# A change to a kernel

A Trainium2 kernel in raw Bass. Each change is traced through the code before it is run; then its result is given, and at the end why.

## The inputs

The reference program's inputs, by name, type and shape:

~~~text
x: float32 [16, 128, 512]
ctx_2048: float32 [16, 128, 512]
L0_xattn_w: float32 [512]
L0_xattn_u: float32 [512]
L0_ffn_gate_w: float32 [8, 512]
L0_ffn_expert_gate_w: float32 [8, 256, 512]
L0_ffn_expert_up_w: float32 [8, 256, 512]
L0_ffn_expert_down_w: float32 [8, 512, 256]
L0_ffn_shared_gate_w: float32 [1024, 512]
L0_ffn_shared_up_w: float32 [1024, 512]
L0_ffn_shared_down_w: float32 [512, 1024]
L0_ffn_shared_expert_gate_w: float32 [1, 512]
~~~

## The kernel

This version passes the check below. Parts that the changes do not touch are left out, as marked.

~~~python
from contextlib import ExitStack
import concourse.bass as bass
from concourse import mybir
F32, F16, I32, U32 = mybir.dt.float32, mybir.dt.float16, mybir.dt.int32, mybir.dt.uint32
ALU, ACT, AX = mybir.AluOpType, mybir.ActivationFunctionType, mybir.AxisListType
ds = bass.ds
P = 128
B, T, H = 16, 128, 512
E, IE, IS, TOPK = 8, 256, 1024, 2
HC = H // P
IC = IE // P
SU = IS // IE
NSLOT = (TOPK * B * T + E * (P - 1)) // P
GUW, DW = HC * 2 * IE, IC * H
UW = GUW + DW
LAG = 2
NX = LAG + 1
NB = 6
SPLIT0 = 1
XS = 1024.0
EPS = 1e-5
RN = E + 1
SHARED, ROUTER = E, E + 1
S_GU, S_D, TANH, KAPPA, YINV = range(5)
HI_LO = [(0, 0), (0, 1), (1, 0)]
WKV0 = E * UW
SH0 = WKV0 + 4 * 2 * H
N_EXP = SU * B
GATHERS = NB
RESULTS = 4
PADS = B * T
LISTS = E * B
XW = H + E
LW = 8
TOP_STEPS, GATE_STEPS, NORM_STEPS, SCALE_STEPS = 3, 1, 3, 10
CONSTS_FIRST, CONSTS, WKVC = 9, 19, 6
LIST_STEPS, ZEROS, PROBS = 5, 8, 4
PART = B - 3
WAIT_STEPS = 5
def wait_from(eng, sem, value):
    if not (isinstance(value, int) and value <= 0):
        eng.wait_ge(sem, value)
def span(ap, start, n):
    return ap[:, start:start + n] if isinstance(start, int) else ap[:, ds(start, n)]
def rows(dram, t):
    return dram[t * P:(t + 1) * P, :] if isinstance(t, int) else dram[ds(t * P, P), :]
SQUARED_IN = [2] + list(range(3, 2 * E - 2, 2))
def squares_of(i):
    return SQUARED_IN.index(i) if i in SQUARED_IN else None
def turns(turn, first=0):
    for i in range(first, B):
        turn(i, None if i < LAG else i - LAG, squares_of(i), squares_of(i - 1), squares_of(i - 2),
             0 if i == SQUARED_IN[0] + 2 else squares_of(i - 3) or None)
class Link:
    def __init__(self, eng, sem):
        self.eng, self.sem, self.n = eng, sem, 0
    def __call__(self, ins):
        self.n += 1
        ins.then_inc(self.sem, 1)
        self.eng.wait_ge(self.sem, self.n)
def build(nc, x, ctx_t, wu, wr, wgu, wd, out):
    ctx = ExitStack()
    with ctx:
        def sb(name, shape, dt=F32):
            return ctx.enter_context(nc.sbuf_tensor(name, shape, dt))
        def bank(name):
            return ctx.enter_context(nc.psum_tensor(name, [P, 512], F32))
        def sems(names):
            return [ctx.enter_context(nc.semaphore(n)) for n in names.split()]
        xn_dram = nc.dram_tensor("xn_rows", (B * T + P, XW), F32).ap()
        ids_dram = nc.dram_tensor("lists", ((LISTS + 1) * P, LW), I32).ap()
# ... lines 72 to 75 left out
        xb, cb = sb("xb", [P, NB * XW]), sb("cb", [P, 2 * H])
        kb, yb, xnb = sb("kb", [P, H]), sb("yb", [P, H]), sb("xnb", [P, H])
# ... lines 78 to 80 left out
        hb = [sb(f"hb{i}", [P, IE]) for i in range(2)]
        hx = [sb(f"hx{i}", [P, 2 * IE], F16) for i in range(2)]
        junk = sb("junk", [P, GUW // 2], mybir.dt.bfloat16)
        ident, ones = sb("ident", [P, P]), sb("ones", [P, P])
        all16, tri16 = sb("all16", [P, P], F16), sb("tri16", [P, P], F16)
        wkvc, wu_sb = sb("wkvc", [P, 8, HC]), sb("wu_sb", [P, 2 * HC])
        wr_raw, wr_hl = sb("wr_raw", [P, HC * RN]), sb("wr_hl", [P, 2, HC * RN], F16)
        st6, mv, nrm = sb("st6", [P, 2, 6]), sb("mv", [P, 2, 2]), sb("nrm", [P, 2, 4])
        mhalf, warm = sb("mhalf", [P, 1]), sb("warm", [P, 1])
        ssq, ssqe = sb("ssq", [P, 2 * SU]), sb("ssqe", [P, 4])
        scw, scf, sci = sb("scw", [P, 2]), sb("scf", [P, 10]), sb("sci", [P, 9], I32)
        scl = sb("scl", [P, (E + 2) * 5])
        lga, mxa, ix8 = sb("lga", [P, B * RN]), sb("mxa", [P, B * 8]), sb("ix8", [P, 8], U32)
        sg = sb("sg", [P, 1])
        chosen = sb("chosen", [P, TOPK])
        gate = sb("gate", [P, B])
        ones2, mask, pos2 = sb("ones2", [P, TOPK, E]), sb("mask", [P, E], F16), sb("pos2", [P, TOPK, E])
        starts, counts, pos = sb("starts", [P, E]), sb("counts", [P, E]), sb("pos", [P, E])
        posf = sb("posf", [P, TOPK])
# ... lines 100 to 105 left out
        def taken(n, at=[0]):
            at[0] += n
            return cb[:, at[0] - n:at[0]]
# ... lines 109 to 117 left out
        KT, YT, XT, LG = bank("KT"), bank("YT"), bank("XT"), bank("LG")
        GU = [bank("GU0"), bank("GU1")]
        HT, DN = bank("HT"), bank("DN")
        small_ld, x_ld, c_ld, e_ld = sems("small_ld x_ld c_ld e_ld")
        sh_ld = sems("sh_ld0 sh_ld1 sh_ld2 sh_ld3")
        sh_gu_hi, sh_gu_lo, sh_d_hi, sh_d_ws, sh_d_lo = sems("sh_gu_hi sh_gu_lo sh_d_hi sh_d_ws sh_d_lo")
        xn_st, out_st = sems("xn_st out_st")
        added, waits_rdy = sems("added0 added1 added2 added3"), sems("waits_rdy")[0]
        consts, tables, tables_act = sems("consts tables tables_act")
        stat1, agg1, norm1, k_rdy, k_t, kp1, exps, v1, v2 = sems(
            "stat1 agg1 norm1 k_rdy k_t kp1 exps v1 v2")
        scans, nd, rcp, ymul, y_rdy, y_t, x1_rdy, stat2, agg2, norm2 = sems(
            "scans nd rcp ymul y_rdy y_t x1_rdy stat2 agg2 norm2")
        xn_rdy, xn_t, x_hi, x_lo, logits, lg_rdy, gate_tanh, top, gated = sems(
            "xn_rdy xn_t x_hi x_lo logits lg_rdy gate_tanh top gated")
        gu, tanh, a1, h_rdy, h_t, h_hi, h_lo, dn, dn_free = sems("gu tanh a1 h_rdy h_t h_hi h_lo dn dn_free")
        sq, sq_sum, sq_red, exponents, scale_step, w_hi, w_ws, w_lo = sems(
            "sq sq_sum sq_red exponents scale_step w_hi w_ws w_lo")
        masked, ranked, listed, scattered, probs_st, weighed, rt, rt_exp, rt_tiles, rt_pos, pads_rdy, may_add = sems(
            "masked ranked listed scattered probs_st weighed rt rt_exp rt_tiles rt_pos pads_rdy may_add")
        ids_zero, ids_zst, ids_ld, ids_f, ids_t, ids_rdy = sems("ids_zero ids_zst ids_ld ids_f ids_t ids_rdy")
        gather = sems("gather0 gather1 gather2 gather3 gather4 gather5")
        g_t, g_hi, g_lo, wr_lo, last_lo, half_rdy, waited = sems("g_t g_hi g_lo wr_lo last_lo half_rdy waited")
        def wkv(t, r, n=1):
            if isinstance(t, int):
                return wall[:, WKV0 + ((t % 2) * 4 + r) * H:WKV0 + ((t % 2) * 4 + r + n) * H]
            return wall[:, ds((t % 2) * (4 * H) + (WKV0 + r * H), n * H)]
        def wkv_chunk(t, r, c):
            off = WKV0 + r * H + c * T
            if isinstance(t, int):
                return wall[:, (t % 2) * 4 * H + off:(t % 2) * 4 * H + off + T]
            return wall[:, ds((t % 2) * (4 * H) + off, T)]
        def part(buf, t):
            return buf[:, (t % 2) * H:(t % 2 + 1) * H] if isinstance(t, int) else buf[:, ds((t % 2) * H, H)]
        def xrow(t):
            return span(xb, (t % NB) * XW, H)
        def xt_row(t, lo):
            return span(xt, (t % NX) * (2 * H) + lo * H, H)
        def split(base, off, n):
            return wall16[:, 2 * base + off:2 * base + off + n] if isinstance(base, int) \
                else wall16[:, ds(base * 2 + off, n)]
        def gate_up(base, lo, c, n=1):
            return split(base, lo * GUW + c * 2 * IE, n * 2 * IE)
        def down(base, lo, c, n=1):
            return split(base, 2 * GUW + lo * DW + c * H, n * H)
        def scale(row, k):
            return span(scl, row * 5 + k, 1)
        def sh_base(s):
            return SH0 + s * UW
        def plain(eng, n):
            if not isinstance(n, int):
                eng.sem_inc(waited, 1)
        block = ctx.enter_context(nc.Block())
        @block.sync
        def _(sp):
            def load_x(t):
                wait_from(sp, out_st, (t - (NB - 1)) * 16)
                wait_from(sp, x_ld, t * 16)
                if t == 3:
                    sp.wait_ge(ids_zst, ZEROS * 16)
                sp.dma_start(xrow(t), rows(x, t)).then_inc(x_ld, 16)
            def load_ctx(t):
                wait_from(sp, y_rdy, t - 1)
                wait_from(sp, c_ld, t * 16)
                sp.dma_start(part(cb, t), rows(ctx_t, t)).then_inc(c_ld, 16)
            def store_xn(t):
                sp.wait_ge(xn_rdy, t + 1)
                sp.dma_start(rows(xn_dram, t)[:, 0:H], xnb[:]).then_inc(xn_st, 16)
            def store_sum(j):
                sp.wait_ge(dn_free, j + 1)
                wait_from(sp, out_st, j * 16)
                sp.dma_start(rows(out, j), xrow(j)).then_inc(out_st, 16)
            def store_probs(k, first, last):
                sp.wait_ge(rt, PROBS * (k + 1))
                sp.dma_start(xn_dram[first * P:last * P, H:XW].rearrange("(t p) e -> p t e", p=P),
                             r_d[:, first * E:last * E].rearrange("p (t e) -> p t e", e=E)).then_inc(probs_st, 16)
            def load_expert(e):
                base = (e + 1) * UW
                wait_from(sp, e_ld, e * 32)
                if e >= 2:
                    sp.wait_ge(sh_gu_lo, SU)
                    sp.wait_ge(sh_d_lo, SU)
                src = (wgu[e], wd[e]) if isinstance(e, int) else tuple(
                    w[ds(e, 1), :, :].rearrange("a p n -> (a p) n") for w in (wgu, wd))
                sp.dma_start(span(wall, base, GUW), src[0]).then_inc(e_ld, 16)
                sp.dma_start(span(wall, base + GUW, DW), src[1]).then_inc(e_ld, 16)
# ... lines 204 to 217 left out
            for r in range(RESULTS):
                sp.dma_start(out[PADS + r * P:PADS + (r + 1) * P, :], zeros).then_inc(ids_zst, 16)
            sp.dma_start(ids_tiles[0:LISTS, :], pad_rows.bitcast(I32)).then_inc(ids_zst, 16)
            sp.dma_start(ids_tiles[LISTS:LISTS + 1, :], pad_rows[0:1, :].bitcast(I32)).then_inc(ids_zst, 16)
            load_expert(0)
            def turn(i, j, sq_e, hi_e, ws_e, lo_e):
# ... lines 224 to 230 left out
                    store_xn(i - 1)
                if j is not None and j > 0:
                    store_sum(j - 1)
                if i + 3 < B:
                    load_x(i + 3)
                if i == B - 1:
                    store_probs(0, 0, PART)
            turns(turn)
            sp.wait_ge(y_rdy, B)
            load_expert(E - 1)
            store_xn(B - 1)
            store_sum(B - LAG - 1)
            store_probs(1, PART, B)
            for j in range(B - LAG, B - 1):
                store_sum(j)
            store_sum(B - 1)
            sp.wait_ge(waits_rdy, WAIT_STEPS)
            for j in range(1, NSLOT):
                for r in range(min(j, RESULTS)):
# ... lines 250 to 261 left out
        def _(pool):
# ... lines 263 to 265 left out
            link(pool.affine_select(out=ident[:], in_=ident[:], compare_op=ALU.not_equal, fill=1.0,
                                    base=0, pattern=[[-1, P]], channel_multiplier=1))
            link(pool.iota(decay[:], [[0, HC], [1, T]], base=0, channel_multiplier=0,
                           allow_small_or_imprecise_dtypes=True))
            for buf in (ssqe, ssq, scf, sci):
                link(pool.memset(buf[:], 0))
            link(pool.memset(mhalf[:], -0.5))
            assert link.n == CONSTS_FIRST
            def other_consts():
                link(pool.memset(all16[:], 1.0))
                link(pool.affine_select(out=tri16[:], in_=all16[:], compare_op=ALU.is_gt, fill=0.0,
                                        base=0, pattern=[[1, P]], channel_multiplier=-1))
                link(pool.iota(toki[:], [[P, B], [0, LW]], base=0, channel_multiplier=1))
                for buf, pattern, channel in ((iota8, [[1, E]], 0), (iotaj, [[1, NSLOT]], 0), (iotap, [[0, 1]], 1),
                                              (starts, [[B * T, E]], 0), (counts, [[B * T, E]], 0),
                                              (own_pads, [[0, (NSLOT + 1) // RESULTS], [P, RESULTS]], 0)):
                    link(pool.iota(buf[:], pattern, base=0, channel_multiplier=channel,
                                   allow_small_or_imprecise_dtypes=True))
                link(pool.iota(less_r[:], [[-1, RESULTS], [0, NSLOT]], base=RESULTS - 1, channel_multiplier=0,
                               allow_small_or_imprecise_dtypes=True))
                assert link.n == CONSTS
                pool.memset(zeros, 0.0).then_inc(ids_zero, 1)
                pool.iota(pad_rows.bitcast(I32), [[1, P], [0, LW]], base=PADS, channel_multiplier=0).then_inc(ids_zero, 1)
            def norm(t, k, stats_rdy, steps, used):
                pool.wait_ge(stats_rdy, t + 1)
                wait_from(pool, used, t)
                nc.gpsimd.tensor_scalar(nrm[:, k, 0:1], mv[:, k, 1:2], EPS, None, ALU.add).then_inc(steps, 1)
                pool.wait_ge(steps, t * NORM_STEPS + 1)
                nc.gpsimd.tensor_tensor(nrm[:, k, 2:3], nrm[:, k, 0:1], mhalf[:], ALU.pow).then_inc(steps, 1)
                pool.wait_ge(steps, t * NORM_STEPS + 2)
                nc.gpsimd.tensor_scalar(nrm[:, k, 3:4], nrm[:, k, 2:3], mv[:, k, 0:1], -1.0, ALU.mult,
                                        ALU.mult).then_inc(steps, 1)
            def first_product(t):
                pool.wait_ge(c_ld, t * 16 + 16)
                pool.wait_ge(exps, t + 1)
                nc.gpsimd.tensor_tensor(wkv(t, 1), wkv(t, 0), part(cb, t), ALU.mult).then_inc(v1, 1)
            def second_product(t):
                nc.gpsimd.tensor_tensor(wkv(t, 3), wkv(t, 2), part(cb, t), ALU.mult).then_inc(v2, 1)
            def quotient(t):
                pool.wait_ge(rcp, t * HC + HC)
                wait_from(pool, y_t, t)
                nc.gpsimd.tensor_tensor(yb[:], wkv(t, 3), wkv(t, 2), ALU.mult).then_inc(ymul, 1)
                pool.wait_ge(ymul, t + 1)
                nc.gpsimd.tensor_scalar(yb[:].rearrange("p (c t) -> p c t", t=T)[:, :, 0:1],
                                        part(cb, t).rearrange("p (c t) -> p c t", t=T)[:, :, 0:1], 1.0, None,
                                        ALU.mult).then_inc(y_rdy, 1)
            def expert_lo(e, k):
                raw = (e + 1) * UW + k * (GUW // 2)
                hi, lo = (gate_up(e * UW, q, 0, HC) if k < 2 else down(e * UW, q, 0, IC) for q in range(2))
                pool.wait_ge(w_ws, e * 3 + k + 1)
                if k < 2:
                    half = GUW // 2
                    hi, lo = split(e * UW, k * half, half), split(e * UW, GUW + k * half, half)
                ins = nc.gpsimd.tensor_tensor(lo, span(wall, raw, GUW // 2), hi, ALU.subtract)
                if k == 2:
                    ins.then_inc(w_lo, 1)
            def scales(k, row):
                base = 0 if isinstance(k, int) and k == 0 else k * SCALE_STEPS + 1
                TS, n = nc.gpsimd.tensor_scalar, 0
                def step(ins, wait=True):
                    nonlocal n
                    n += 1
                    ins.then_inc(scale_step, 1)
                    if wait:
                        pool.wait_ge(scale_step, base + n)
                pool.wait_ge(exponents, k * 3 + 3)
                field = [scf[:, 4 + f:5 + f] for f in range(5)]
                e_gu, e_d, h_gu, h_d, tmp = (scf[:, c:c + 1] for c in (0, 1, 2, 3, 9))
                step(TS(scf[:, 0:4], sci[:, 0:4], 1.0, None, ALU.mult))
                step(TS(scf[:, 4:6], scf[:, 2:4], -1.0, 205.0, ALU.mult, ALU.add), False)
                step(TS(field[TANH], h_gu, 38.0, None, ALU.add), False)
                step(TS(tmp, h_gu, 2.0, 83.0, ALU.mult, ALU.add), False)
                step(TS(field[YINV], e_gu, -84.0, None, ALU.add))
                step(nc.gpsimd.tensor_tensor(field[KAPPA], tmp, e_gu, ALU.subtract), False)
                step(nc.gpsimd.tensor_tensor(field[YINV], field[YINV], h_d, ALU.add))
                step(TS(field[YINV], field[YINV], 0.0, 254.0, ALU.max, ALU.min))
                step(TS(sci[:, 4:9], scf[:, 4:9], float(1 << 23), None, ALU.mult))
                step(pool.tensor_copy(span(scl, row * 5, 5).bitcast(I32), sci[:, 4:9]))
                assert n == SCALE_STEPS
            norm(0, 0, agg1, norm1, k_rdy)
            def scatter(t):
                if t == 0:
                    pool.wait_ge(ids_zst, ZEROS * 16)
                pool.wait_ge(listed, t * LIST_STEPS + LIST_STEPS)
                for k in range(t * TOPK, (t + 1) * TOPK):
                    pool.indirect_dma_start(ids_dram, bass.IndirectOffsetOnAxis(ap=posi[:, k:k + 1], axis=0),
                                            toki[:, t * LW:(t + 1) * LW], None).then_inc(scattered, 16)
            def shared_d_lo(s):
                raw, base = (4 + s) * UW, sh_base(s)
                pool.wait_ge(sh_d_ws, s + 1)
                nc.gpsimd.tensor_tensor(down(base, 1, 0, IC), span(wall, raw + GUW, DW), down(base, 0, 0, IC),
                                        ALU.subtract).then_inc(sh_d_lo, 1)
# ... lines 358 to 374 left out
            def turn(i, j, sq_e, hi_e, ws_e, lo_e):
                if i >= 4:
                    scatter(i - 4)
                pool.wait_ge(nd, i + 1)
                if i >= 3:
                    pool.wait_ge(masked, (i - 2) * 2)
# ... lines 381 to 389 left out
                if lo_e is not None:
                    expert_lo(lo_e, 2)
                if ws_e:
                    expert_lo(ws_e, 0)
                if i + 2 < B:
                    norm(i + 2, 0, agg1, norm1, k_rdy)
                if i == LAG:
                    shared_d_lo(2)
                    shared_d_lo(3)
                if i + 1 < B:
                    first_product(i + 1)
                    second_product(i + 1)
                quotient(i)
                if sq_e is not None:
                    scales(sq_e + 2, sq_e)
            turns(turn, LAG)
            expert_lo(E - 2, 1)
            expert_lo(E - 2, 2)
            norm(B - 1, 1, agg2, norm2, xn_rdy)
            scatter(B - 4)
            for t in range(B - 3, B):
                scatter(t)
# ... lines 412 to 428 left out
            def add_rows(j):
                pool.wait_ge(dn_free, j + (B + 1))
                if j == 0:
                    pool.wait_ge(out_st, 16 * B)
                wait_from(pool, may_add, j)
                pool.indirect_dma_start(out, bass.IndirectOffsetOnAxis(ap=idsa[:, j:j + 1], axis=0), ye[j % RESULTS],
                                        None, compute_op=ALU.add).then_inc(added[j % RESULTS], 16)
            for j in range(GATHERS):
                gather_tile(j)
# ... lines 438 to 443 left out
        def _(act):
            def square(src, junk, n, out1):
                nc.scalar.activation(junk, src, ACT.Square, accum_out=out1).then_inc(sq, 1)
            act.wait_ge(consts, CONSTS_FIRST)
            nc.scalar.activation(warm[:], mhalf[:], ACT.Tanh).then_inc(tables_act, 1)
            act.wait_ge(tables, WKVC)
            nc.scalar.activation(wkvc[:, 6, :], wkvc[:, 5, :], ACT.Exp).then_inc(tables_act, 1)
            act.wait_ge(small_ld, 32)
            square(wr_raw[:], junk[:, 0:HC * RN], HC * RN, ssqe[:, 0:1])
            def first_norm(t):
                act.wait_ge(norm1, (t + 1) * NORM_STEPS)
                wait_from(act, k_t, t)
                nc.scalar.activation(kb[:], xrow(t), ACT.Identity, bias=nrm[:, 0, 3:4],
                                     scale=nrm[:, 0, 2:3]).then_inc(k_rdy, 1)
            def second_norm(t):
                act.wait_ge(norm2, (t + 1) * NORM_STEPS)
                wait_from(act, xn_t, t)
                wait_from(act, xn_st, 16 * t)
                nc.scalar.activation(xnb[:], xrow(t), ACT.Identity, bias=nrm[:, 1, 3:4],
                                     scale=nrm[:, 1, 2:3]).then_inc(xn_rdy, 1)
            def both_exps(t):
                act.wait_ge(kp1, t + 1)
                wait_from(act, ymul, t - 1)
                for c in range(HC):
                    nc.scalar.activation(wkv_chunk(t, 2, c), wkv_chunk(t, 1, c), ACT.Exp, bias=wkvc[:, 4, c:c + 1])
                nc.scalar.activation(wkv(t, 0), wkv(t, 1), ACT.Exp).then_inc(exps, 1)
            def act_hi(t):
                act.wait_ge(xn_t, t + 1)
                if not isinstance(t, int) or t >= NX:
                    act.wait_ge(gu, (t - NX + 1) * SU)
                nc.scalar.activation(xt_row(t, 0), XT[:], ACT.Copy, scale=XS).then_inc(x_hi, 1)
            def router_out(t):
                act.wait_ge(logits, t + 1)
                nc.scalar.activation(lga[:, t * RN:(t + 1) * RN], LG[:, 0:RN], ACT.Copy, scale=scale(ROUTER, YINV)).then_inc(lg_rdy, 1)
                act.wait_ge(lg_rdy, t + 1)
                wait_from(act, gated, t * GATE_STEPS)
                nc.scalar.activation(sg[:], lga[:, t * RN + E:(t + 1) * RN], ACT.Tanh, scale=0.5).then_inc(gate_tanh, 1)
            def probs_exp(k, first, last):
                act.wait_ge(rt, k * PROBS + 1)
                nc.scalar.activation(r_d[:, first * E:last * E], r_d[:, first * E:last * E], ACT.Exp).then_inc(rt_exp, 1)
            def unit_tanh(n, par, row):
                act.wait_ge(gu, n + 1)
                wait_from(act, h_rdy, n - 1)
                plain(act, n)
                nc.scalar.activation(th[par][:], GU[par][:, 0:IE], ACT.Tanh, scale=scale(row, TANH)).then_inc(tanh, 1)
            def unit_hi(n, par):
                act.wait_ge(h_t, n + 1)
                wait_from(act, dn, n - 1)
                nc.scalar.activation(hx[par][:, 0:IE], HT[:, 0:IE], ACT.Copy).then_inc(h_hi, 1)
            def gu_square(s):
                act.wait_ge(sh_ld[s], 32)
                wait_from(act, sq_sum, 1)
                square(span(wall, (4 + s) * UW, GUW), span(wall, sh_base(s), GUW), GUW, ssq[:, s:s + 1])
            def d_square(s):
                square(span(wall, (4 + s) * UW + GUW, DW), span(wall, sh_base(s) + GUW, DW), DW, ssq[:, SU + s:SU + s + 1])
            def shared_gu_hi(s):
                act.wait_ge(scale_step, 2 * SCALE_STEPS + 1)
                nc.scalar.activation(gate_up(sh_base(s), 0, 0, HC), span(wall, (4 + s) * UW, GUW), ACT.Copy,
                                     scale=scale(SHARED, S_GU)).then_inc(sh_gu_hi, 1)
            def shared_d_split(s):
                raw = span(wall, (4 + s) * UW + GUW, DW)
                nc.scalar.activation(down(sh_base(s), 0, 0, IC), raw, ACT.Copy,
                                     scale=scale(SHARED, S_D)).then_inc(sh_d_hi, 1)
                act.wait_ge(sh_d_hi, s + 1)
                nc.scalar.activation(raw, raw, ACT.Copy, scale=scale(SHARED, S_D)).then_inc(sh_d_ws, 1)
            def expert_square(e, k):
                if k == 0:
                    act.wait_ge(e_ld, (e + 1) * 32)
                    act.wait_ge(sq_sum, e + 2)
                act.wait_ge(sq, e * 3 + (2 * SU + 1 + k))
                n = GUW // 2
                square(span(wall, (e + 1) * UW + k * n, n), junk[:], n, ssqe[:, (0, 2, 1)[k]:(0, 2, 1)[k] + 1])
            def expert_piece(e, k):
# ... lines 517 to 521 left out
                if k < 3:
                    hi = split(e * UW, k * half, half) if k < 2 else down(e * UW, 0, 0, IC)
                    nc.scalar.activation(hi, raw, ACT.Copy, scale=scale(e, S_GU if k < 2 else S_D)).then_inc(w_hi, 1)
                else:
                    act.wait_ge(w_hi, e * 3 + (2 + k - 3))
                    nc.scalar.activation(raw, raw, ACT.Copy, scale=scale(e, S_GU if k < 5 else S_D)).then_inc(w_ws, 1)
            first_norm(0)
            both_exps(0)
# ... lines 530 to 535 left out
            act.wait_ge(scale_step, SCALE_STEPS + 1)
            nc.scalar.activation(wr_hl[:, 0, :], wr_raw[:], ACT.Copy, scale=scale(ROUTER, S_GU)).then_inc(w_hi, 1)
            gu_square(2)
            d_square(2)
# ... lines 540 to 548 left out
            shared_d_split(0)
            first_norm(3)
            shared_gu_hi(3)
            def turn(i, j, sq_e, hi_e, ws_e, lo_e):
                n = j * SU
                if j is not None and j > 0:
                    unit_hi(n - 1, 1)
                unit_tanh(n, 0, SHARED)
                router_out(i - 2)
                if i == B - 1:
                    probs_exp(0, 0, PART)
                if i == LAG:
                    shared_d_split(1)
                if sq_e is not None:
                    expert_square(sq_e, 0)
                    expert_square(sq_e, 1)
                unit_hi(n, 0)
                unit_tanh(n + 1, 1, SHARED)
                if sq_e is not None:
                    expert_square(sq_e, 2)
                second_norm(i - 1)
                if i == LAG:
                    shared_d_split(2)
                    shared_d_split(3)
                if i + 1 < B:
                    both_exps(i + 1)
                unit_hi(n + 1, 1)
                unit_tanh(n + 2, 0, SHARED)
                act_hi(i - 1)
                if i + 2 < B:
                    first_norm(i + 2)
                unit_hi(n + 2, 0)
                unit_tanh(n + 3, 1, SHARED)
                if hi_e is not None:
                    for k in range(4):
                        expert_piece(hi_e, k)
                if hi_e == 0:
                    expert_piece(0, 4)
                    expert_piece(0, 5)
# ... lines 588 to 591 left out
            def gathered_hi(j, r):
                act.wait_ge(g_t, j + 1)
                wait_from(act, gu, N_EXP + j - 1)
                nc.scalar.activation(xe[r][:, 0:H], XT[:], ACT.Copy, scale=XS).then_inc(g_hi, 1)
            n = SU * (B - LAG)
            unit_hi(n - 1, 1)
# ... lines 598 to 624 left out
            unit_tanh(n + 3, 1, SHARED)
            def expert_unit(j, r, ahead=True):
                e = act.value_load(span(eidi[0:1, :], j, 1), min_val=0, max_val=E - 1)
                if ahead:
                    gathered_hi(j + 1, 1 - r)
                unit_hi(N_EXP + j - 1, (N_EXP + 1 + r) % 2)
                unit_tanh(N_EXP + j, (N_EXP + r) % 2, e)
# ... lines 632 to 636 left out
        def _(pe):
            def transposes(dst, src, n, done):
                for c in range(n):
                    ins = nc.tensor.transpose(dst[:, c * P:(c + 1) * P], src[:, c * P:(c + 1) * P], ident[:])
                ins.then_inc(done, 1)
            def keys_t(t):
                pe.wait_ge(k_rdy, t + 1)
                wait_from(pe, kp1, t)
                transposes(KT, kb, HC, k_t)
            def y_back(t):
                pe.wait_ge(y_rdy, t + 1)
                wait_from(pe, x1_rdy, t)
                transposes(YT, yb, HC, y_t)
            def xn_t_(t):
                pe.wait_ge(xn_rdy, t + 1)
                wait_from(pe, x_lo, t)
                transposes(XT, xnb, HC, xn_t)
            def router(t, sums_before=None):
                pe.wait_ge(x_lo, t + 1)
                if isinstance(t, int) and t == 0:
                    pe.wait_ge(wr_lo, 1)
# ... lines 658 to 660 left out
                for m in range(3 * HC):
                    c, (xp, wp) = m // 3, HI_LO[m % 3]
                    ins = nc.tensor.matmul(LG[:, 0:RN], span(xt, (t % NX) * (2 * H) + (xp * H + c * P), P),
                                           wr_hl[:, wp, c * RN:(c + 1) * RN], start=m == 0, stop=m == 3 * HC - 1)
                ins.then_inc(logits, 1)
            def sum_squares(k, squares, routed):
                pe.wait_ge(sq, squares)
                wait_from(pe, lg_rdy, routed)
                wait_from(pe, sq_red, k)
                if isinstance(k, int) and k == 1:
                    nc.tensor.matmul(LG[:, 0:2 * SU], ones[:], ssq[:], start=True, stop=True).then_inc(sq_sum, 1)
                    return
                nc.tensor.matmul(LG[:, 0:2], ones[:], ssqe[:, 0:2], start=True, stop=False)
                nc.tensor.matmul(LG[:, 0:2], ones[:], ssqe[:, 2:4], start=False, stop=True).then_inc(sq_sum, 1)
            def ranks(t, routed=None):
                pe.wait_ge(masked, t * 2 + 2)
                pe.wait_ge(lg_rdy, t + 2 if routed is None else routed)
                nc.tensor.matmul(LG[:, 16:16 + E], tri16[:], mask[:], start=True, stop=True)
                nc.tensor.matmul(LG[:, 16 + E:16 + 2 * E], all16[:], mask[:], start=True, stop=True).then_inc(ranked, 1)
            def products(par, lhs, base, first, last):
                for m in range(first, last):
                    c, (xp, wp) = m // 3, HI_LO[m % 3]
                    ins = nc.tensor.matmul(GU[par][:], lhs(xp, c), gate_up(base, wp, c), start=m == 0,
                                           stop=m == 3 * HC - 1)
                return ins
            def hidden_t(n, par):
                pe.wait_ge(h_rdy, n + 1)
                wait_from(pe, h_lo, n)
                transposes(HT, hb[par], IC, h_t)
            def down_products(n, par, base, start, stop, sums):
                pe.wait_ge(h_lo, n + 1)
                if start:
                    wait_from(pe, dn_free, sums)
                for m in range(3 * IC):
                    c, (hp, wp) = m // 3, HI_LO[m % 3]
                    ins = nc.tensor.matmul(DN[:], hx[par][:, hp * IE + c * P:hp * IE + (c + 1) * P],
                                           down(base, wp, c), start=start and m == 0, stop=stop and m == 3 * IC - 1)
                ins.then_inc(dn, 1)
            def unit(n, par, lhs, base, before, between=None, beyond=None):
                wait_from(pe, h_rdy, n - 1)
# ... lines 701 to 711 left out
            def shared_down(j, u):
                return sh_base(u), u == 0, u == SU - 1, j
# ... lines 714 to 754 left out
            def gathered_t(j, r):
                pe.wait_ge(gather[r], 16 * (j // GATHERS + 1) if isinstance(j, int)
                           else ((j - r) // GATHERS) * 16 + 16)
                wait_from(pe, g_lo, j)
                transposes(XT, xg[r], HC, g_t)
            def listed_before(t):
                pe.wait_ge(listed, (t - 1) * LIST_STEPS + 2)
            def third_last_ranks():
                listed_before(B - 3)
                ranks(B - 3, B - 2)
            def last_router():
                router(B - 1)
            def last_ranks():
                listed_before(B - 1)
                ranks(B - 1, B)
# ... lines 770 to 779 left out
            def lists_t():
                pe.wait_ge(ids_f, 1)
                nc.tensor.transpose(KT[:, 0:NSLOT], ids_float, ident[0:NSLOT, 0:NSLOT]).then_inc(ids_t, 1)
# ... lines 783 to 785 left out
            def expert_of(j):
                return pe.value_load(span(eidi[0:1, :], j, 1), min_val=0, max_val=E - 1) * UW
            base_of = []
            def next_slot(j):
                base_of.append(expert_of(j))
                if j > 0:
                    gathered_t(j, j % GATHERS)
            def expert_unit(j, ahead=True):
                r = j % 2
                if j == 4:
                    pe.wait_ge(last_lo, 1)
                before = shared_down(B - 1, SU - 2 + j) if j < 2 else (base_of[j - 2], True, True, j + (B - 2))
                pe.wait_ge(g_lo, j + 1)
                unit(N_EXP + j, r, lambda xp, c: xe[r][:, xp * H + c * P:xp * H + (c + 1) * P], base_of[j], before,
                     (lambda: next_slot(j + 1)) if ahead else None)
# ... lines 801 to 810 left out
        def _(dve):
            TT, STT = nc.vector.tensor_tensor, nc.vector.scalar_tensor_tensor
            def grid(ap):
                return ap.rearrange("p (c t) -> p c t", t=T)
            def keys(t):
                dve.wait_ge(k_t, t + 1)
                wait_from(dve, ymul, t - 1)
                TT(wkv(t, 1), KT[:], growth[:], ALU.subtract).then_inc(kp1, 1)
            def scan_e(t):
                dve.wait_ge(c_ld, t * 16 + 16)
                dve.wait_ge(v1, t + 1)
                nc.vector.tensor_tensor_scan(wkv(t, 0), decay[:], wkv(t, 0), 0.0, ALU.mult, ALU.add).then_inc(scans, 1)
            def scan_ev(t):
                nc.vector.tensor_tensor_scan(wkv(t, 1), decay[:], wkv(t, 1), 0.0, ALU.mult, ALU.add).then_inc(scans, 1)
            def add_now(t):
                dve.wait_ge(scans, t * 2 + 2)
                dve.wait_ge(v2, t + 1)
                now, before = grid(wkv(t, 2, 2))[:, :, 1:T], grid(wkv(t, 0, 2))[:, :, 0:T - 1]
                TT(now, now, before, ALU.add).then_inc(nd, 1)
            def reciprocals(t, first, n):
                if first == 0:
                    dve.wait_ge(nd, t + 1)
                for c in range(first, first + n):
                    a = wkv_chunk(t, 2, c)
                    nc.vector.reciprocal(a, a).then_inc(rcp, 1)
            def read_row(t, k, stat):
                nc.vector.bn_stats(st6[:, k, :], xrow(t)).then_inc(stat, 1)
            def mean_var(t, k, stat, agg, used):
                dve.wait_ge(stat, t + 1)
                wait_from(dve, used, t * NORM_STEPS)
                nc.vector.bn_aggr(mv[:, k, :], st6[:, k, :]).then_inc(agg, 1)
            def first_stats(t):
                dve.wait_ge(x_ld, t * 16 + 16)
                wait_from(dve, agg1, t)
                read_row(t, 0, stat1)
                mean_var(t, 0, stat1, agg1, norm1)
            def residual_and_stats(t):
                dve.wait_ge(y_t, t + 1)
                TT(xrow(t), YT[:], xrow(t), ALU.add).then_inc(x1_rdy, 1)
                dve.wait_ge(x1_rdy, t + 1)
                read_row(t, 1, stat2)
                mean_var(t, 1, stat2, agg2, norm2)
            def act_lo(t):
                dve.wait_ge(x_hi, t + 1)
                STT(xt_row(t, 1), XT[:], XS, xt_row(t, 0), ALU.mult, ALU.subtract).then_inc(x_lo, 1)
            def small_steps(t=None, l=None, k=None):
                TS, base = nc.vector.tensor_scalar, None if l is None else l * LIST_STEPS
                if t is not None:
                    dve.wait_ge(lg_rdy, t + 1)
                    nc.vector.max(mxa[:, t * 8:(t + 1) * 8], lga[:, t * RN:t * RN + E]).then_inc(top, 1)
                if k is not None:
                    if not isinstance(k, int) or k > 0:
                        dve.wait_ge(scale_step, k * SCALE_STEPS + 1)
                    dve.wait_ge(sq_sum, k + 1)
                    if isinstance(k, int) and k == 1:
                        ins = nc.vector.tensor_reduce(scw[:], LG[:, 0:2 * SU].rearrange("p (a s) -> p a s", s=SU),
                                                      AX.X, ALU.max)
                    else:
                        ins = nc.vector.tensor_copy(scw[:], LG[:, 0:2])
                    ins.then_inc(sq_red, 1)
                if l is not None:
                    dve.wait_ge(ranked, l + 1)
                    TT(pos[:], counts[:], LG[:, 16:16 + E], ALU.add).then_inc(listed, 1)
                if t is not None:
                    dve.wait_ge(top, t * TOP_STEPS + 1)
                    nc.vector.max_index(ix8[:], mxa[:, t * 8:(t + 1) * 8], lga[:, t * RN:t * RN + E]).then_inc(top, 1)
                if k is not None:
                    dve.wait_ge(sq_red, k + 1)
                    TS(sci[:, 0:2], scw[:].bitcast(I32), 23, None, ALU.logical_shift_right).then_inc(exponents, 1)
                if l is not None:
                    dve.wait_ge(listed, base + 1)
                    TT(counts[:], counts[:], LG[:, 16 + E:16 + 2 * E], ALU.add).then_inc(listed, 1)
                    TT(pos2[:], ones2[:], pos[:].unsqueeze(1).to_broadcast([P, TOPK, E]), ALU.mult).then_inc(listed, 1)
                if t is not None:
                    dve.wait_ge(gate_tanh, t + 1)
                    TS(span(gate, t, 1), sg[:], 1.0, half_y[:], ALU.add, ALU.mult).then_inc(gated, 1)
                if k is not None:
                    dve.wait_ge(exponents, k * 3 + 1)
                    TS(sci[:, 2:4], sci[:, 0:2], 1, None, ALU.add).then_inc(exponents, 1)
                if l is not None:
                    dve.wait_ge(listed, base + 3)
                    nc.vector.tensor_reduce(posf[:], pos2[:], AX.X, ALU.add).then_inc(listed, 1)
                if k is not None:
                    dve.wait_ge(exponents, k * 3 + 2)
# ... lines 895 to 902 left out
            def choices(t):
                dve.wait_ge(top, t * TOP_STEPS + TOP_STEPS)
                wait_from(dve, listed, t * LIST_STEPS)
                TT(ones2[:], iota8[:].unsqueeze(1).to_broadcast([P, TOPK, E]),
                   chosen[:].unsqueeze(2).to_broadcast([P, TOPK, E]), ALU.is_equal).then_inc(masked, 1)
                dve.wait_ge(masked, t * 2 + 1)
                TT(mask[:], ones2[:, 0, :], ones2[:, 1, :], ALU.add).then_inc(masked, 1)
            def shared_gu_lo(s):
                base = sh_base(s)
                dve.wait_ge(sh_gu_hi, s + 1)
                STT(gate_up(base, 1, 0, HC), span(wall, (4 + s) * UW, GUW), scale(SHARED, S_GU),
                    gate_up(base, 0, 0, HC), ALU.mult, ALU.subtract).then_inc(sh_gu_lo, 1)
# ... lines 915 to 924 left out
            def hidden(n, par, row):
                dve.wait_ge(tanh, n + 1)
                STT(th[par][:], th[par][:], 1.0, GU[par][:, 0:IE], ALU.add, ALU.mult).then_inc(a1, 1)
                dve.wait_ge(a1, n + 1)
                wait_from(dve, h_t, n - 1)
                STT(hb[par][:], th[par][:], scale(row, KAPPA), GU[par][:, IE:2 * IE], ALU.mult,
                    ALU.mult).then_inc(h_rdy, 1)
            def hidden_lo(n, par):
                dve.wait_ge(h_hi, n + 1)
                TT(hx[par][:, IE:2 * IE], HT[:, 0:IE], hx[par][:, 0:IE], ALU.subtract).then_inc(h_lo, 1)
            def accumulate(j):
                dve.wait_ge(gated, j * GATE_STEPS + GATE_STEPS)
                dve.wait_ge(dn, j * SU + SU)
                STT(xrow(j), DN[:], span(gate, j, 1), xrow(j), ALU.mult, ALU.add).then_inc(dn_free, 1)
# ... lines 939 to 980 left out
            shared_gu_lo(1)
            dve.wait_ge(consts, CONSTS)
            def turn(i, j, sq_e, hi_e, ws_e, lo_e):
                n = j * SU
# ... lines 985 to 996 left out
                if i == LAG:
                    shared_gu_lo(2)
                if i + 2 < B:
                    first_stats(i + 2)
                hidden_lo(n, 0)
                if later:
                    accumulate(j - 1)
                if i == B - 1:
                    probabilities(0, 0, PART)
                reciprocals(i, 0, 1)
                hidden(n + 1, 1, SHARED)
                if i == LAG:
                    shared_gu_lo(3)
                if i + 1 < B:
                    keys(i + 1)
                reciprocals(i, 1, 2)
                hidden_lo(n + 1, 1)
                reciprocals(i, 3, 1)
                hidden(n + 2, 0, SHARED)
                act_lo(i - 1)
                if i == 2:
                    dve.wait_ge(scale_step, 2 * SCALE_STEPS + 1)
                    nc.vector.tensor_scalar(half_y[:], scale(SHARED, YINV), 0.5, None, ALU.mult).then_inc(half_rdy, 1)
                    dve.wait_ge(half_rdy, 1)
                small_steps(None if i < 2 else i - 2, None if i < 3 else i - 3, None if sq_e is None else sq_e + 2)
                if i == B - 1:
                    choices(B - 3)
                hidden_lo(n + 2, 0)
                hidden(n + 3, 1, SHARED)
            step = Link(dve, rt)
            def logits_off_max(first, last):
                if first == 0:
                    dve.wait_ge(y_rdy, B - 1)
                dve.wait_ge(top, TOP_STEPS * last)
                n = last - first
                step(TT(r_d[:, first * E:last * E].rearrange("p (t e) -> p t e", e=E),
                        lga[:, first * RN:last * RN].rearrange("p (t e) -> p t e", e=RN)[:, :, 0:E],
                        mxa[:, first * 8:last * 8].rearrange("p (t e) -> p t e", e=8)[:, :, 0:1].to_broadcast([P, n, E]),
                        ALU.subtract))
            def probabilities(k, first, last):
                r3 = r_d[:, first * E:last * E].rearrange("p (t e) -> p t e", e=E)
                dve.wait_ge(rt_exp, k + 1)
                step(nc.vector.tensor_reduce(r_sum[:, first:last], r3, AX.X, ALU.add))
                step(nc.vector.reciprocal(r_inv[:, first:last], r_sum[:, first:last]))
                step(TT(r3, r3, r_inv[:, first:last].unsqueeze(2).to_broadcast([P, last - first, E]), ALU.mult))
                assert step.n == PROBS * (k + 1)
            tile_step = Link(dve, rt_tiles)
            def rows_of_lists():
# ... lines 1045 to 1058 left out
                step(nc.vector.tensor_reduce(r_of[:, 1:2], r_row, AX.X, ALU.add))
                TS(listi[:], r_of[:, 1:2], iotap[:], float(LISTS), ALU.add, ALU.min).then_inc(rt_pos, 1)
            def experts_of_slots():
                step = tile_step
# ... lines 1063 to 1082 left out
            def gathered_lo(j, r):
                dve.wait_ge(g_hi, j + 1)
                STT(xe[r][:, H:2 * H], XT[:], XS, xe[r][:, 0:H], ALU.mult, ALU.subtract).then_inc(g_lo, 1)
# ... lines 1086 to 1128 left out
            def expert_rows(j):
                if j >= RESULTS:
                    dve.wait_ge(added[j % RESULTS], 16 * (j // RESULTS))
                dve.wait_ge(weighed, j + 1)
                dve.wait_ge(dn, j + (N_EXP + 1))
                nc.vector.tensor_scalar(ye[j % RESULTS], DN[:], scale(expert_at[j], YINV), span(wsl, j, 1), ALU.mult,
                                        ALU.mult).then_inc(dn_free, 1)
# ... lines 1136 to 1156 left out
def kernel(**inputs):
# ... lines 1158 to 1160 left out
    def halves(gate, up):
        both = np.stack([gate.reshape(-1, IE, HC, P), up.reshape(-1, IE, HC, P)], axis=1)
        return both.transpose(0, 4, 3, 1, 2).reshape(-1, P, GUW)
    def downs(w):
        return w.reshape(-1, H, IC, P).transpose(0, 3, 2, 1).reshape(-1, P, DW)
# ... lines 1166 to 1180 left out
    aps = {n: nc.dram_tensor(n, v.shape, F32, kind="ExternalInput").ap() for n, v in arrays.items()}
    out = nc.dram_tensor("out", (B * T + RESULTS * P, H), F32, kind="ExternalOutput").ap()
# ... lines 1183 to 1186 left out
~~~

## The check

Each version is built for the chip and then run in the instruction-level simulator with its race detector on. The run must end, and the outputs must be finite and agree with the reference within bounds. A version can fail by a data race, a semaphore race, a deadlock, NaN or inf, wrong values, a read of memory that it has not written, or a refusal by the build. The simulator fills memory that was never written with NaN and refuses most reads of bytes that still belong to an earlier tile.

## Change 1, to the kernel above

~~~diff
--- before.py
+++ after.py
@@ -1,3 +1,4 @@
+import math
 from contextlib import ExitStack
 import concourse.bass as bass
 from concourse import mybir
@@ -19,6 +20,10 @@
 SPLIT0 = 1
 XS = 1024.0
 EPS = 1e-5
+DIV = LAG + 1
+GUESS_SCALE, GUESS_BIAS = -math.log(2) / (1 << 23), 127 * math.log(2) + math.log(2 / 2.0614756908398154)
+DIV_SCALE = 1.0002892772687446
+DIV_BIAS, DIV_ADD = (-0.691182891301668, -1.8095403018701928), (0.9041945157263527, 0.3453715725662169)
 RN = E + 1
 SHARED, ROUTER = E, E + 1
 S_GU, S_D, TANH, KAPPA, YINV = range(5)
@@ -33,7 +38,7 @@
 XW = H + E
 LW = 8
 TOP_STEPS, GATE_STEPS, NORM_STEPS, SCALE_STEPS = 3, 1, 3, 10
-CONSTS_FIRST, CONSTS, WKVC = 9, 19, 6
+CONSTS_FIRST, CONSTS, WKVC = 9, 22, 6
 LIST_STEPS, ZEROS, PROBS = 5, 8, 4
 PART = B - 3
 WAIT_STEPS = 5
@@ -87,6 +92,7 @@
         wr_raw, wr_hl = sb("wr_raw", [P, HC * RN]), sb("wr_hl", [P, 2, HC * RN], F16)
         st6, mv, nrm = sb("st6", [P, 2, 6]), sb("mv", [P, 2, 2]), sb("nrm", [P, 2, 4])
         mhalf, warm = sb("mhalf", [P, 1]), sb("warm", [P, 1])
+        divc = sb("divc", [P, 3])
         ssq, ssqe = sb("ssq", [P, 2 * SU]), sb("ssqe", [P, 4])
         scw, scf, sci = sb("scw", [P, 2]), sb("scf", [P, 10]), sb("sci", [P, 9], I32)
         scl = sb("scl", [P, (E + 2) * 5])
@@ -126,6 +132,7 @@
         consts, tables, tables_act = sems("consts tables tables_act")
         stat1, agg1, norm1, k_rdy, k_t, kp1, exps, v1, v2 = sems(
             "stat1 agg1 norm1 k_rdy k_t kp1 exps v1 v2")
+        guessed, tried, corrected, half_div, y_first = sems("guessed tried corrected half_div y_first")
         scans, nd, rcp, ymul, y_rdy, y_t, x1_rdy, stat2, agg2, norm2 = sems(
             "scans nd rcp ymul y_rdy y_t x1_rdy stat2 agg2 norm2")
         xn_rdy, xn_t, x_hi, x_lo, logits, lg_rdy, gate_tanh, top, gated = sems(
@@ -178,6 +185,7 @@
                 sp.dma_start(xrow(t), rows(x, t)).then_inc(x_ld, 16)
             def load_ctx(t):
                 wait_from(sp, y_rdy, t - 1)
+                wait_from(sp, y_first, t - 1 - DIV)
                 wait_from(sp, c_ld, t * 16)
                 sp.dma_start(part(cb, t), rows(ctx_t, t)).then_inc(c_ld, 16)
             def store_xn(t):
@@ -237,6 +245,7 @@
                     store_probs(0, 0, PART)
             turns(turn)
             sp.wait_ge(y_rdy, B)
+            sp.wait_ge(y_first, B - DIV)
             load_expert(E - 1)
             store_xn(B - 1)
             store_sum(B - LAG - 1)
@@ -272,6 +281,8 @@
             link(pool.memset(mhalf[:], -0.5))
             assert link.n == CONSTS_FIRST
             def other_consts():
+                for k, value in enumerate((GUESS_BIAS, *DIV_BIAS)):
+                    link(pool.memset(divc[:, k:k + 1], value))
                 link(pool.memset(all16[:], 1.0))
                 link(pool.affine_select(out=tri16[:], in_=all16[:], compare_op=ALU.is_gt, fill=0.0,
                                         base=0, pattern=[[1, P]], channel_multiplier=-1))
@@ -309,6 +320,14 @@
                 nc.gpsimd.tensor_scalar(yb[:].rearrange("p (c t) -> p c t", t=T)[:, :, 0:1],
                                         part(cb, t).rearrange("p (c t) -> p c t", t=T)[:, :, 0:1], 1.0, None,
                                         ALU.mult).then_inc(y_rdy, 1)
+            def trial(t):
+                pool.wait_ge(guessed, t - DIV + 1)
+                nc.gpsimd.tensor_tensor(wkv(t, 2), wkv(t, 2), wkv(t, 0), ALU.mult).then_inc(tried, 1)
+                nc.gpsimd.tensor_tensor(wkv(t, 3), wkv(t, 3), wkv(t, 0), ALU.mult).then_inc(ymul, 1)
+                pool.wait_ge(y_t, t)
+                nc.gpsimd.tensor_scalar(yb[:].rearrange("p (c t) -> p c t", t=T)[:, :, 0:1],
+                                        part(cb, t).rearrange("p (c t) -> p c t", t=T)[:, :, 0:1], 1.0, None,
+                                        ALU.mult).then_inc(y_first, 1)
             def expert_lo(e, k):
                 raw = (e + 1) * UW + k * (GUW // 2)
                 hi, lo = (gate_up(e * UW, q, 0, HC) if k < 2 else down(e * UW, q, 0, IC) for q in range(2))
@@ -396,10 +415,13 @@
                 if i == LAG:
                     shared_d_lo(2)
                     shared_d_lo(3)
+                if i >= DIV:
+                    trial(i)
                 if i + 1 < B:
                     first_product(i + 1)
                     second_product(i + 1)
-                quotient(i)
+                if i < DIV:
+                    quotient(i)
                 if sq_e is not None:
                     scales(sq_e + 2, sq_e)
             turns(turn, LAG)
@@ -463,7 +485,7 @@
                                      scale=nrm[:, 1, 2:3]).then_inc(xn_rdy, 1)
             def both_exps(t):
                 act.wait_ge(kp1, t + 1)
-                wait_from(act, ymul, t - 1)
+                wait_from(act, y_rdy, t - 1)
                 for c in range(HC):
                     nc.scalar.activation(wkv_chunk(t, 2, c), wkv_chunk(t, 1, c), ACT.Exp, bias=wkvc[:, 4, c:c + 1])
                 nc.scalar.activation(wkv(t, 0), wkv(t, 1), ACT.Exp).then_inc(exps, 1)
@@ -490,6 +512,16 @@
                 act.wait_ge(h_t, n + 1)
                 wait_from(act, dn, n - 1)
                 nc.scalar.activation(hx[par][:, 0:IE], HT[:, 0:IE], ACT.Copy).then_inc(h_hi, 1)
+            def guess(t):
+                act.wait_ge(nd, t + 1)
+                nc.scalar.activation(wkv(t, 0), wkv(t, 2).bitcast(I32), ACT.Exp, bias=divc[:, 0:1],
+                                     scale=GUESS_SCALE).then_inc(guessed, 1)
+            def correction(t):
+                act.wait_ge(tried, t - DIV + 1)
+                nc.scalar.activation(wkv(t, 1), wkv(t, 2), ACT.Square, bias=divc[:, 1:2],
+                                     scale=DIV_SCALE).then_inc(corrected, 1)
+                nc.scalar.activation(wkv(t, 2), wkv(t, 2), ACT.Square, bias=divc[:, 2:3],
+                                     scale=DIV_SCALE).then_inc(corrected, 1)
             def gu_square(s):
                 act.wait_ge(sh_ld[s], 32)
                 wait_from(act, sq_sum, 1)
@@ -555,6 +587,8 @@
                     unit_hi(n - 1, 1)
                 unit_tanh(n, 0, SHARED)
                 router_out(i - 2)
+                if i >= DIV:
+                    guess(i)
                 if i == B - 1:
                     probs_exp(0, 0, PART)
                 if i == LAG:
@@ -575,6 +609,8 @@
                 unit_hi(n + 1, 1)
                 unit_tanh(n + 2, 0, SHARED)
                 act_hi(i - 1)
+                if i >= DIV:
+                    correction(i)
                 if i + 2 < B:
                     first_norm(i + 2)
                 unit_hi(n + 2, 0)
@@ -645,6 +681,7 @@
                 transposes(KT, kb, HC, k_t)
             def y_back(t):
                 pe.wait_ge(y_rdy, t + 1)
+                wait_from(pe, y_first, t - DIV + 1)
                 wait_from(pe, x1_rdy, t)
                 transposes(YT, yb, HC, y_t)
             def xn_t_(t):
@@ -670,8 +707,7 @@
                 if isinstance(k, int) and k == 1:
                     nc.tensor.matmul(LG[:, 0:2 * SU], ones[:], ssq[:], start=True, stop=True).then_inc(sq_sum, 1)
                     return
-                nc.tensor.matmul(LG[:, 0:2], ones[:], ssqe[:, 0:2], start=True, stop=False)
-                nc.tensor.matmul(LG[:, 0:2], ones[:], ssqe[:, 2:4], start=False, stop=True).then_inc(sq_sum, 1)
+                nc.tensor.matmul(LG[:, 0:4], ones[:], ssqe[:], start=True, stop=True).then_inc(sq_sum, 1)
             def ranks(t, routed=None):
                 pe.wait_ge(masked, t * 2 + 2)
                 pe.wait_ge(lg_rdy, t + 2 if routed is None else routed)
@@ -827,6 +863,14 @@
                 dve.wait_ge(v2, t + 1)
                 now, before = grid(wkv(t, 2, 2))[:, :, 1:T], grid(wkv(t, 0, 2))[:, :, 0:T - 1]
                 TT(now, now, before, ALU.add).then_inc(nd, 1)
+            def divide(t):
+                dve.wait_ge(ymul, t + 1)
+                dve.wait_ge(corrected, (t - DIV) * 2 + 2)
+                STT(wkv(t, 3), wkv(t, 1), DIV_ADD[0], wkv(t, 3), ALU.add, ALU.mult).then_inc(half_div, 1)
+                dve.wait_ge(half_div, t - DIV + 1)
+                dve.wait_ge(y_t, t)
+                STT(grid(yb[:])[:, :, 1:T], grid(wkv(t, 2))[:, :, 1:T], DIV_ADD[1], grid(wkv(t, 3))[:, :, 1:T], ALU.add,
+                    ALU.mult).then_inc(y_rdy, 1)
             def reciprocals(t, first, n):
                 if first == 0:
                     dve.wait_ge(nd, t + 1)
@@ -866,7 +910,7 @@
                         ins = nc.vector.tensor_reduce(scw[:], LG[:, 0:2 * SU].rearrange("p (a s) -> p a s", s=SU),
                                                       AX.X, ALU.max)
                     else:
-                        ins = nc.vector.tensor_copy(scw[:], LG[:, 0:2])
+                        ins = nc.vector.tensor_reduce(scw[:], LG[:, 0:4].rearrange("p (s a) -> p a s", a=2), AX.X, ALU.add)
                     ins.then_inc(sq_red, 1)
                 if l is not None:
                     dve.wait_ge(ranked, l + 1)
@@ -1003,17 +1047,22 @@
                     accumulate(j - 1)
                 if i == B - 1:
                     probabilities(0, 0, PART)
-                reciprocals(i, 0, 1)
+                if i < DIV:
+                    reciprocals(i, 0, 1)
                 hidden(n + 1, 1, SHARED)
                 if i == LAG:
                     shared_gu_lo(3)
                 if i + 1 < B:
                     keys(i + 1)
-                reciprocals(i, 1, 2)
+                if i < DIV:
+                    reciprocals(i, 1, 2)
                 hidden_lo(n + 1, 1)
-                reciprocals(i, 3, 1)
+                if i < DIV:
+                    reciprocals(i, 3, 1)
                 hidden(n + 2, 0, SHARED)
                 act_lo(i - 1)
+                if i >= DIV:
+                    divide(i)
                 if i == 2:
                     dve.wait_ge(scale_step, 2 * SCALE_STEPS + 1)
                     nc.vector.tensor_scalar(half_y[:], scale(SHARED, YINV), 0.5, None, ALU.mult).then_inc(half_rdy, 1)
~~~

### Trace

1. Hunks in order.
- Constants: `DIV = LAG + 1` = 3, guess and correction coefficients; `CONSTS` 19 to 22.
- `divc` [P, 3], 12 bytes per partition; five semaphores `guessed tried corrected half_div y_first`.
- sync: `load_ctx` also waits `y_first`; the tail waits `y_first >= B - DIV`.
- pool: three memsets of `divc`; new `trial`; `quotient` only for i < 3.
- act: `both_exps` waits `y_rdy` instead of `ymul`; new `guess`, `correction`.
- pe: `y_back` waits `y_first`; `sum_squares` becomes one matmul of four columns.
- dve: new `divide`; reciprocals only for i < 3; the `scw` copy becomes a reduce.

2. Constants. `for k, value in enumerate((GUESS_BIAS, *DIV_BIAS))` emits three linked memsets, so 19 + 3 = 22 and the assert holds. They come after `CONSTS_FIRST`, in `other_consts`. Act reads `divc` as a bias first in `guess(3)`. Does anything order that read after the memsets? Act prints only `consts >= CONSTS_FIRST`. But `guess(3)` waits `nd >= 4`, from DVE `add_now(3)`, which waits `v2 >= 4`, incremented by pool `second_product(3)`. That is issued in the pool turn i = 2, after the whole printed preamble; where `other_consts()` is called is in left-out lines. Each Link step makes pool wait for its own memset before going on, and DVE itself does `dve.wait_ge(consts, CONSTS)` before its turns, so `add_now` inside a turn follows all 22. `add_now(3)` belongs to turn 3 or the end of turn 2, both after that wait. Closed by `dve.wait_ge(consts, CONSTS)` and the `nd` wait.

3. Arithmetic. After `add_now`, wkv(t,2) holds denominator d for columns 1..T-1 and wkv(t,3) the numerator. `guess` reads d's bits as int32 and computes exp(-ln2·bits/2^23 + 127 ln2 + c). With d = 2^e(1+m), bits/2^23 = e+127+m, so the result is 2^-e·2^-m·k, k = 2/2.0614757 = 0.97018. d·guess = k(1+m)2^-m, between 0.9702 and about 0.9702·1.0615 = 1.0298. So z lies in 1 ± 0.03.

4. Correction: y ≈ num·guess·p(z), p(z) = ((sz+b0)²+a0)((sz+b1)²+a1). At z = 1, s = 1.000289: first 0.309106² = 0.095547 + 0.904195 = 0.999741; second (-0.809251)² = 0.654887 + 0.345372 = 1.000259. The product is 1.000000. Slope of log p: 2·0.309106 + 2·(-0.809251) = -1.00029. That matches 1/z. At z = 1.03 (sz = 1.030298): first 0.339115² = 0.114999 + 0.904195 = 1.019194; second (-0.779242)² = 0.607218 + 0.345372 = 0.952590. Product 0.970874; 1/1.03 = 0.970874. Accurate to about 1e-6. Act exp's error cancels since z uses the same guess. fp32 of the int32 bits loses at most 64 units, 1e-5 relative in the guess, also cancelled.

5. Columns at t = 0 of each chunk: `add_now` leaves wkv(t,2) there as the raw exp with the current-key bonus and wkv(t,3) its product with v, both finite. The `yb` first column is v, written by pool in `trial`; `divide` writes columns 1..T-1 only. The two writes are disjoint.

6. Is `wkv(t,0)` free when `guess(t)` overwrites it? Its last reader is `add_now(t)`, which increments `nd`; `guess` waits `nd >= t+1`. Is wkv(t,1) free for `correction`? It is read by the same `add_now`, and `tried` follows `guessed` follows `nd`. In place: `correction`'s second activation writes wkv(t,2) over its own input, the same view that the first activation, issued just before it on act, reads. Pool's second multiply in `trial` touches wkv(t,3) and wkv(t,0) only, so the early `tried` increment releases just wkv(t,2), which was finished. The first square writes wkv(t,1), which pool does not touch. Closed by the split of `tried` and `ymul`.

7. Counts. `guessed`: one per t from 3, wait t-2, right. `corrected`: two per t, wait (t-3)·2+2. `ymul`: t+1 for t < 3 from `quotient`, then one per `trial`; `divide` waits t+1. `half_div` one each. `y_rdy`: t < 3 from pool, t >= 3 from DVE. At t = 3, can the DVE increment land before pool's third? `divide(3)` waits `ymul >= 4`, from `trial(3)`, which pool issues after `quotient(2)`. It also waits `y_t >= 3`, which needs PE's `y_back(2)`, which waits `y_rdy >= 3`. So the increment is ordered. `y_first`: 13 in all, `B - DIV` = 13.

8. `yb` reuse. `trial(t)` waits `y_t >= t` before its column write, and `divide` waits the same; PE's `y_back(t-1)` has finished reading. `y_back(t)` waits `y_rdy >= t+1` and `y_first >= t-2`: at t = 3, 1. Both writers are covered.

9. `wkv` parity reuse. `keys(t)` writes wkv(t,1) over t-2's: waits `ymul >= t-1`, meaning `ymul` of t-2. For t-2 >= 3, wkv(t-2,1) is read by `divide(t-2)`'s first STT on the same DVE queue. `keys(i+1)` in turn i follows `divide(i-1)` of the previous turn, and there `divide`'s second STT waits `half_div`, so that first read is complete. `keys(t)` is also after act's write, by `corrected`. `both_exps(t)` writes wkv(t,2), read by `divide(t-2)`'s second STT: now waits `y_rdy >= t-1`, which covers it. Row 0 of t-2 is read by pool's `trial` through `ymul`; `y_rdy` follows `ymul`. For wkv(t,3), `second_product(t)` on pool: `first_product(t)` waits `exps >= t+1`, which follows `y_rdy >= t-1`, after `divide`'s read of row 3. At t = 3,4 (older tiles 1,2), `y_rdy` from pool follows its `ymul` wait. Closed.

10. `part(cb, t)`: `load_ctx(t)` overwrites tile t-2; it waits `y_rdy >= t-1` and `y_first >= t-4`. At t = 5: `y_first >= 1`, tile 3's column read. `first_product` of tile t-2 is implied by `y_rdy`. The tail's two waits cover `load_expert(E-1)`, whose span e+1 = 8 is `wkv` space at `WKV0 = E*UW`; `y_rdy >= 16` covers `divide(15)`, and `y_first` covers trial.

11. Deadlock over turns. Turn i = 3: act does `unit_tanh(12-...)`, `router_out(1)`, `guess(3)` waiting `nd >= 4`. `add_now(3)` in DVE is in the left-out part of the turn; pool waits `nd >= i+1` at its turn's top, so it comes early. Does DVE need something act issues after `guess` before it reaches `add_now(3)`? The head of the DVE turn is left out; the lines printed after it start with `shared_gu_lo`, `first_stats`, `hidden_lo(n, 0)`, where `hidden_lo(n)` needs act's `unit_hi(n,0)` after `guess`. `reciprocals(i, 0, 1)` came after it, with `nd` waited on by its first trip, so `add_now` precedes it in the old order, in the hidden head.

12. Could the hidden head hold `act`-dependent work past `guess`? It may hold `hidden(n,0)`, needing `unit_tanh(n,0)`, issued before `guess`, and scans needing `v1` from pool and `exps` from act's previous turn. `residual_and_stats(i-1)` needs `y_t >= i`, i.e. `divide(i-1)` in the previous DVE turn and `trial(i-1)` in the previous pool turn. Consistent.

13. Pool: `trial(i)` waits `guessed` (act early in turn i), then `y_t >= i`, PE's `y_back(i-1)`, needing `y_rdy >= i`: `divide(i-1)` late in DVE turn i-1. That needs `corrected`, act turn i-1 after `act_hi(i-2)`. Act's `act_hi` needs `xn_t`. In turn i, pool's first_product(i+1) follows `trial`; it waits `exps >= i+2`: act `both_exps(i+1)` waits `kp1 >= i+2` and `y_rdy >= i`, i.e. `divide(i-1)`. DVE `keys(i+1)` comes before `divide(i)` in its turn and waits only k_t and `ymul >= i`. Act's `correction(i)` waits `tried`, pool before first_product. No cycle. DVE's `divide(i)` waits `corrected`, act after `unit_tanh(n+2)` which needs `h_rdy >= n+1`..., `act_hi(i-1)`; `hidden(n+2)` is before `divide`, fed by act's earlier `unit_tanh(n+2)`. `act_lo(i-1)` likewise. Pool's norm(i+2) precedes `trial` and waits only earlier stats.

14. `second_norm(i-1)` on act waits `norm2`; pool's norm for it is in left-out lines ahead of `trial`; those lines also preceded `quotient`. The PE position of `y_back(i)` is left out. Last turn 15: `trial`, `divide` issue; `y_back(15)` follows.

15. `sum_squares`: output LG[:, 0:4], fp32, 16 bytes. Routing writes columns 0:9, ranks 16:32, so no new column is hit; the wait on `lg_rdy` and `sq_red` stays. Did the old pair sum ssqe[0]+ssqe[2] and ssqe[1]+ssqe[3]? The reduce must pair s with s+2. `rearrange("p (s a) -> p a s", a=2)`: index = 2s + a, output [p, a, s], reduce over s (X) gives a: LG[a] + LG[2+a]. Matches. Shape [P,2] into `scw`. The start flag clears the bank's bits as before, and ssqe was zeroed by pool. The reduce reads one PSUM input, legal. For k = 0, ssqe columns 1..3 hold zeros.

16. Operands: pool `trial` uses SBUF only; act int32 input with bias a pointer; DVE STT has all SBUF operands at partition 0. The int32 input conversion in activation is a dtype read; ScalarE computes in fp32, which the Trainium skill supports. Exp and Square add no race: tables switch by set.

17. Forecast. The riskiest new access is act's overwrite of the `wkv(t, 2)` row in `both_exps`, closed by `wait_from(act, y_rdy, t - 1)`; the mixed-engine `y_rdy` is closed by `dve.wait_ge(y_t, t)`. The remaining doubt is the left-out head of the turns. A pass is expected.

Verdict before the run: it passes the check (chance of passing: 77 in 100).

### Result

The version failed with a data race.

~~~text
RaceCondition: Single-core race (core 0)
WRITE(cb) without proper synchronization with prior op READ(cb) which is Pool instruction #326, but this WRITE is only synchronized with Pool instructions through #325.
Prior Instruction I-2571 :  PL TensorScalarPtr wait:S[y_t]>=14 out=[dt.float32@yb_set:[[512, 128], [128, 4]]] in=[dt.float32@cb_set:[[1024, 128], [128, 4]], 1] op0=AluOpType.mult reverse0=False op1=AluOpType.bypass reverse1=False apply_transpose=False is_tensor_scalar_addr=False is_scalar_tensor_tensor=False is_tensor_tensor_scan=False negate_second_output=False  update:S[y_first]++1
Current Instruction I-13029 : DVE TensorTensor wait:S[top]>=39 out=[dt.float32@cb_set:[[1024, 128], [1, 104]]] in=[dt.float32@lga_set:[[144, 128], [9, 13], [1, 8]], dt.float32@mxa_set:[[128, 128], [8, 13], [0, 8]]] op=AluOpType.subtract  update:S[rt]++1
~~~

## Trying a fix

The read, Pool #326, waits `y_t` >= 14 and updates `y_first`: it is the last operation of `trial(14)`, reading the even half of `cb`. The write, I-13029, is the subtract in `logits_off_max(0, PART)`: 104 = 13 * E columns at the start of `cb`, in that half; its `top` >= 39 is `TOP_STEPS * 13`. Its guard `dve.wait_ge(y_rdy, B - 1)` used to count Pool's final read. After the change, the fifteenth `y_rdy` comes from `divide(14)`, which follows only `ymul` >= 15, the update of `trial(14)`'s second multiply, #325. The guard must also count tile 14's `y_first`, number 14 - `DIV` + 1 = 12 = `B - 1 - DIV`. Step 10 checks loads, not this scratch reuse. The printed guards in `load_ctx`, `y_back` and the sync tail already count both; a wait at this write leaves `divide` alone.

~~~diff
--- before.py
+++ after.py
@@ -1077,4 +1077,5 @@
                 if first == 0:
                     dve.wait_ge(y_rdy, B - 1)
+                    dve.wait_ge(y_first, B - 1 - DIV)
                 dve.wait_ge(top, TOP_STEPS * last)
                 n = last - first
~~~

The twelfth `y_first` is posted by the read in the message, so the subtract follows it. `trial(14)` needs only `guessed` and `y_t` >= 14, both due before this write, so no cycle appears. The later scratch in the odd half likely follows `residual_and_stats(15)`, whose `y_t` >= 16 includes `y_first` >= 13. The risk is a left-out guard in the tail that still counts only `y_rdy` or `ymul`; a pass is more likely. Chance of passing: 86 in 100.

The patched version passed the check.

The run confirms that ordering the write after the twelfth `y_first` clears the race; the patched version was not run on a chip. The patch cures the fault and gives up only the overlap of this subtract with `trial(14)`'s last read. A `y_first` wait in `divide` would also serve. "follows only `ymul` >= 15" is false: `divide(14)` also waits for `corrected`, `half_div` and `y_t`. The forecast guessed at left-out lines for later scratch.

## Why change 1 failed

A wait by itself releases a buffer only if its count cannot be reached before every earlier read of the buffer has completed. In the kernel before the change, `quotient` ended with that read and itself incremented `y_rdy`, so one count covered both `yb` and `cb`. A chip could be harmed: nothing in the printed code orders this read before this write, and the Trainium skill's overview calls the engines unsynchronized, so a late Pool read could put a logit difference into `yb`.

The trace in hindsight. No step visited `logits_off_max`. Step 10 closed `part(cb, t)` after checking only `load_ctx`, assuming that it was the only place that relied on `y_rdy` to release `cb`. Step 7 recorded that `y_rdy` passes to DVE for t >= 3, yet its waiters were not all listed. One more is printed, before the write to `r_d`. That wait has no data reason unless `r_d` lies in `cb`, and the printed helper `taken` hands out slices of `cb`.

Step 4's slope is also loose: -1.00029 omits the factor denominators and `DIV_SCALE`; with them it is about -1.0000. Two sampled points do not establish its 1e-6 claim. Step 11 misnumbers act's unit: at i = 3, `j` is 1 and `n = j * SU` is 4, so the call is `unit_tanh(4, 0, SHARED)`. Step 13's claim that `norm(i + 2)` waits only earlier stats omits its wait on `k_rdy` (`wait_from(pool, used, t)`), and the stats it waits for come from `first_stats(i + 2)` in the same DVE turn. None of these slips bears on the race.

To carry over. When a change moves a buffer's last read from one semaphore's increment to another's, list every wait on the old semaphore, including waits guarding scratch carved from that buffer, and check that each reuse they guard is still ordered after the read, by that wait or by another order.
